# Reordering of TensorE, GpSimd and VectorE work inside the fused linear-attention and FP4 feed-forward kernel, to fill waits on the running state and bring the hidden quantisation forward

A Trainium2 kernel in raw Bass, reviewed for correctness before it was run.

## The reference

~~~python
import numpy as np
import jax
import jax.numpy as jnp
def _softmax(x, axis=-1):
    return jax.nn.softmax(x, axis=axis)
def _gelu(x):
    return jax.nn.gelu(x, approximate=True)
def _silu(x):
    return jax.nn.silu(x)
def _sigmoid(x):
    return jax.nn.sigmoid(x)
def _layernorm(x, axis=-1, eps=1e-05):
    m = jnp.mean(x, axis=axis, keepdims=True)
    v = jnp.var(x, axis=axis, keepdims=True)
    return (x - m) / jnp.sqrt(v + eps)
def _scatter_add(tgt, idx, src, axis=0):
    return tgt.at[idx].add(src)
def _segment_sum(src, seg, n):
    return jax.ops.segment_sum(src, seg, n)
kernel_name = 'mk_seq_preln_d1_jaxref_r4_5ae320'
def setup_inputs(seed: int=0):
    np.random.seed(seed)
    _w = jnp.asarray
    def _L0_attn_setup():
        import jax, jax.numpy as jnp
        import numpy as np
        B, N, DIM, H, DH = (1, 512, 256, 16, 64)
        EPS = 0.001
        def _split_heads(t):
            b, n, _ = t.shape
            return t.reshape(b, n, H, DH).transpose(0, 2, 1, 3)
        key = jax.random.key(seed)
        ks = jax.random.split(key, 6)
        x = jax.random.normal(ks[0], (B, N, DIM), dtype=jnp.float32)
        scale = 1.0 / np.sqrt(DIM)
        Wq = jax.random.normal(ks[1], (DIM, H * DH), dtype=jnp.float32) * scale
        Wk = jax.random.normal(ks[2], (DIM, H * DH), dtype=jnp.float32) * scale
        Wv = jax.random.normal(ks[3], (DIM, H * DH), dtype=jnp.float32) * scale
        Wo = jax.random.normal(ks[4], (H * DH, DIM), dtype=jnp.float32) * (1.0 / np.sqrt(H * DH))
        bo = jax.random.normal(ks[5], (DIM,), dtype=jnp.float32) * 0.01
        return {'x': x, 'Wq': Wq, 'Wk': Wk, 'Wv': Wv, 'Wo': Wo, 'bo': bo}
    _L0_attn_in = _L0_attn_setup()
    def _L0_ffn_setup():
        import jax, jax.numpy as jnp
        import numpy as np
        BLOCK = 16
        _GRID = jnp.array([0.0, 0.5, 1.0, 1.5, 2.0, 3.0, 4.0, 6.0], dtype=jnp.float32)
        _MID = jnp.array([0.25, 0.75, 1.25, 1.75, 2.5, 3.5, 5.0], dtype=jnp.float32)
        def fp4_quant_dequant(x):
            shape = x.shape
            xb = x.reshape(shape[:-1] + (shape[-1] // BLOCK, BLOCK))
            scale = jnp.max(jnp.abs(xb), axis=-1, keepdims=True) / 6.0
            scale = jnp.maximum(scale, jnp.float32(1e-12))
            xn = xb / scale
            idx = jnp.searchsorted(_MID, jnp.abs(xn))
            q = _GRID[idx] * jnp.sign(xn) * scale
            return q.reshape(shape)
        def fp4_linear(x, w):
            xq = fp4_quant_dequant(x)
            wq = fp4_quant_dequant(w)
            return jnp.einsum('bsk,nk->bsn', xq, wq)
        key = jax.random.key(seed)
        k1, k2, k3, k4 = jax.random.split(key, 4)
        H, I = (256, 704)
        x = jax.random.normal(k1, (4, 1024, H), dtype=jnp.float32)
        w_gate = jax.random.normal(k2, (I, H), dtype=jnp.float32) * 0.02
        w_up = jax.random.normal(k3, (I, H), dtype=jnp.float32) * 0.02
        w_down = jax.random.normal(k4, (H, I), dtype=jnp.float32) * 0.02
        return {'x': x, 'w_gate': w_gate, 'w_up': w_up, 'w_down': w_down}
    _L0_ffn_in = _L0_ffn_setup()
    _d = {'L0_attn_x': _L0_attn_in['x'], 'L0_attn_Wq': _L0_attn_in['Wq'], 'L0_attn_Wk': _L0_attn_in['Wk'], 'L0_attn_Wv': _L0_attn_in['Wv'], 'L0_attn_Wo': _L0_attn_in['Wo'], 'L0_attn_bo': _L0_attn_in['bo'], 'L0_ffn_w_gate': _L0_ffn_in['w_gate'], 'L0_ffn_w_up': _L0_ffn_in['w_up'], 'L0_ffn_w_down': _L0_ffn_in['w_down']}
    _x0 = _d['L0_attn_x']
    _d['L0_attn_x'] = jax.random.normal(jax.random.fold_in(jax.random.key(seed), 1), (16, 512, 256), dtype=_x0.dtype)
    del _x0
    return _d
def reference(L0_attn_x, L0_attn_Wq, L0_attn_Wk, L0_attn_Wv, L0_attn_Wo, L0_attn_bo, L0_ffn_w_gate, L0_ffn_w_up, L0_ffn_w_down):
    def _L0_attn_ref(x, Wq, Wk, Wv, Wo, bo):
        import jax, jax.numpy as jnp
        import numpy as np
        B, N, DIM, H, DH = (1, 512, 256, 16, 64)
        EPS = 0.001
        def _split_heads(t):
            b, n, _ = t.shape
            return t.reshape(b, n, H, DH).transpose(0, 2, 1, 3)
        b, n, _ = x.shape
        q = _split_heads(x @ Wq)
        k = _split_heads(x @ Wk)
        v = _split_heads(x @ Wv)
        q = jax.nn.relu(q) + EPS
        k = jax.nn.relu(k) + EPS
        k_cumsum = jnp.cumsum(k, axis=2)
        context = jnp.cumsum(jnp.einsum('bhnd,bhne->bhnde', k, v), axis=2)
        D_inv = 1.0 / jnp.einsum('bhnd,bhnd->bhn', k_cumsum, q)
        attn = jnp.einsum('bhnd,bhnde,bhn->bhne', q, context, D_inv)
        attn = attn.transpose(0, 2, 1, 3).reshape(b, n, H * DH)
        return attn @ Wo + bo
    def _L0_ffn_ref(x, w_gate, w_up, w_down):
        import jax, jax.numpy as jnp
        import numpy as np
        BLOCK = 16
        _GRID = jnp.array([0.0, 0.5, 1.0, 1.5, 2.0, 3.0, 4.0, 6.0], dtype=jnp.float32)
        _MID = jnp.array([0.25, 0.75, 1.25, 1.75, 2.5, 3.5, 5.0], dtype=jnp.float32)
        def fp4_quant_dequant(x):
            shape = x.shape
            xb = x.reshape(shape[:-1] + (shape[-1] // BLOCK, BLOCK))
            scale = jnp.max(jnp.abs(xb), axis=-1, keepdims=True) / 6.0
            scale = jnp.maximum(scale, jnp.float32(1e-12))
            xn = xb / scale
            idx = jnp.searchsorted(_MID, jnp.abs(xn))
            q = _GRID[idx] * jnp.sign(xn) * scale
            return q.reshape(shape)
        def fp4_linear(x, w):
            xq = fp4_quant_dequant(x)
            wq = fp4_quant_dequant(w)
            return jnp.einsum('bsk,nk->bsn', xq, wq)
        gate = fp4_linear(x, w_gate)
        y = fp4_linear(x, w_up)
        h = jax.nn.silu(gate) * y
        return fp4_linear(h, w_down)
    x = L0_attn_x
    x = x + _L0_attn_ref(_layernorm(x, axis=-1), L0_attn_Wq, L0_attn_Wk, L0_attn_Wv, L0_attn_Wo, L0_attn_bo)
    x = x + _L0_ffn_ref(_layernorm(x, axis=-1), L0_ffn_w_gate, L0_ffn_w_up, L0_ffn_w_down)
    return x
_drawn_inputs = setup_inputs
def setup_inputs(seed=0):
    import zlib
    import numpy as np
    out = dict(_drawn_inputs(seed))
    spreads = {}
    factors = {'L0_attn_bo': 5.269}
    for name, (base, spread) in spreads.items():
        noise = np.random.default_rng([zlib.crc32(name.encode()), seed]).standard_normal(out[name].shape)
        drawn = base * np.exp(spread * noise) if base else spread * noise
        out[name] = jnp.asarray(drawn.astype(out[name].dtype))
    for name, factor in factors.items():
        out[name] = (out[name] * factor).astype(out[name].dtype)
    return out
~~~

## The kernel before

This version passed the check below.

Parts that the change does not touch are left out, as marked.

~~~python
from contextlib import ExitStack
import concourse.bass as bass
from concourse import mybir
ALU = mybir.AluOpType
ACT = mybir.ActivationFunctionType
AX = mybir.AxisListType
F32 = mybir.dt.float32
F32R = mybir.dt.float32r
I32 = mybir.dt.int32
BF16 = mybir.dt.bfloat16
P = 128
HALF = 2
FP4_BLOCK = 16
QK_EPS = 0.001
LN_EPS = 1e-5
SCALE_FLOOR = 1e-12
SQUARE_SCALE = 2.0 ** 11 / 6.0 ** 0.5
SQUARE_SHIFT = 341.0 * 2.0 ** 14
TIE_DOWN = 1.0 - 2.0 ** -22
class Banks:
    def __init__(self, table):
        self.table = table
# ... lines 23 to 32 left out
def build_program(nc, x, Wq, Wk, Wv, Wo, bo, w_gate, w_up, w_down, out):
    SEQS, N, DIM = x.shape
    INNER = Wq.shape[1]
    FFN = w_gate.shape[0]
    DH = 64
    HEADS = INNER // DH
    PAIRS = HEADS // 2
    CHUNKS = N // P
    UNITS = CHUNKS // HALF
    ALL_CHUNKS = SEQS * CHUNKS
    ALL_HALVES = SEQS * UNITS
    KD = DIM // P
    KI = INNER // P
    KF = -(-FFN // P)
    FPAD = KF * P
    FH = FFN // 2
    VW = DH + 1
    XB, HB = DIM // FP4_BLOCK, FFN // FP4_BLOCK
    HALF_PAIRS = PAIRS // 2
    HALF_COLS = HALF_PAIRS * VW
    HQ_GROUPS = [(0, 4), (4, KF)]
# ... lines 54 to 56 left out
    with ExitStack() as ctx:
        def sb(name, shape, dt=F32):
            return ctx.enter_context(nc.sbuf_tensor(name, shape, dt))
        def sem(name):
            return ctx.enter_context(nc.semaphore(name))
# ... lines 62 to 110 left out
        banks_all = ctx.enter_context(nc.psum_tensor("bank", [P, 8, 512], F32))
# ... lines 112 to 156 left out
        def side_by_side(name, c, n):
            k = bank_of[name, c, n]
            assert bank_of[name, c, n + 1] == k + 1
            return banks_all[:, k:k + 2, 0:HALF_COLS]
        def exists(n, count):
            return 0 <= n < count
        def run_steps(step):
# ... lines 164 to 169 left out
        for c in range(CHUNKS):
            odd, update = c % 2 == 1, c < CHUNKS - 1
            keys += [("none", "c", c)] * (c == 2) + [("late_kv", c, n) for n in range(2) if c]
            keys += [("x", c, 0)] * (not odd) + [("scores", c, n) for n in range(2 if update else 4)]
            keys += [("k", c, n) for n in range(2) if update] + [("xq", c, 0)]
            keys += [("v", c, n) for n in range(2)] + [("kv", c, n) for n in range(2) if update]
# ... lines 176 to 181 left out
        QK_ORDER = [0, 4, 2, 6, 1, 5, 3, 7]
# ... lines 183 to 214 left out
        GATE_UP_JOBS = len(ffn_jobs)
        ffn_jobs += [("down", r, FFN) for r in range(KD)]
        JOBS_AT = {(0, "attend"): (0,), (0, "update"): (1,), (0, "end"): (2,), (1, "scores"): (3,),
                   (1, "project"): (4,), (1, "end"): (5,), (2, "update"): (6,), (2, "end"): (7,)}
        def jobs_at(g, place):
            return JOBS_AT.get((g, place), ())
# ... lines 221 to 224 left out
        W_BANKS = [("hq", 0, 0), ("hq", 0, 1), ("gate_up", 0, 2), ("xq", 1, 0), ("gate_up", 1, 0), ("gate_up", 1, 2),
# ... lines 226 to 255 left out
        def _(sp):
# ... lines 257 to 297 left out
            def step(b, c):
                g, u = CHUNKS * b + c, UNITS * b + c // 2
                if c % 2 == 1 and exists(u + 2, ALL_HALVES):
                    load_x(u + 2, c // 2)
                if exists(g - 3, ALL_CHUNKS):
                    sp.wait_ge(out_ready, g - 2)
                    sp.dma_start(out_chunks[g - 3], out_sb[:, c % 2, :]).then_inc(out_stored[c % 2], 16)
            run_steps(step)
            for k in range(2):
                sp.wait_ge(out_stored[k], 16 * ALL_CHUNKS // 2)
        @block.tensor
        def _(pe):
# ... lines 310 to 322 left out
            def project_v(b, c, u, t, first=0):
                for n in range(2):
# ... lines 325 to 331 left out
                    product(dst, lambda kt: xT_hi[:, kt, t, at], lambda kt: wv_hi[:, kt, cols], KD, first=True)
                    if c == "first" and not t:
                        pe.wait_ge(attn_w_ready, 2)
                    product(dst, lambda kt: xT_hi[:, kt, t, at], lambda kt: wv_lo[:, kt, cols], KD)
                    pe.wait_ge(xT_ready, 2 * u + n + 1)
                    product(dst, lambda kt: xT_lo[:, kt, t, at], lambda kt: wv_hi[:, kt, cols], KD, last=True
                            ).then_inc(v_projected, 1)
            def project_qk(b, c, u, n0, n1):
                pe.wait_ge(xT_ready, 2 * u + 2)
                for n in range(n0, n1):
# ... lines 342 to 373 left out
                    to = [banks.take(pe, ("scores", c, 2 * n + odd), b, probs_ready,
                                        lambda b, m=2 * n + odd: 4 * (CHUNKS * b + c) + m + 1) for odd in range(2)]
                    for j in (2 * n, 2 * n + 1):
                        for pair in (j, j + PAIRS // 2):
                            step = 1 + pair // (PAIRS // 2)
                            cols = slice(j % 2 * 3, j % 2 * 3 + 1 + step, step)
                            for odd in range(2):
                                rows = slice(DH * odd, DH * odd + DH)
                                dst = bank[to[odd]][key_rows(pair, False), 0:6 * DH].rearrange(
                                    "p (a t) -> p a t", t=DH)[:, cols, :]
                                pe.matmul(dst, qkT[rows, PAIRS + pair, key_cols(t, pair, False)],
                                          qkT[rows, pair, t * P:(t + 1) * P].rearrange("p (a t) -> p a t", t=DH),
                                          start=True, stop=True)
                        for pair in (j + PAIRS // 2, j):
                            for odd in range(2):
                                rows = slice(DH * odd, DH * odd + DH)
                                last = pe.matmul(bank[to[odd]][key_rows(pair, True), late_cols(pair)],
                                                 qkT[rows, PAIRS + pair, key_cols(t, pair, True)],
                                                 qkT[rows, pair, t * P + DH:(t + 1) * P], start=True, stop=True)
                    last.then_inc(scores_done, 2)
            def turn_k(b, c):
                t = c % 2
                for n in range(2):
                    k = banks.take(pe, ("k", c, n), b, k_ready, lambda b, n=n: 2 * ((CHUNKS - 1) * b + c) + n + 1)
                    for j in range(4):
                        last = pe.transpose(turn[k][:, j, :], qkT[:, PAIRS + 4 * n + j, t * P:(t + 1) * P], ident[:])
                    last.then_inc(k_turned, 1)
            def keys_by_values(c, kv, late):
                for j in range(HALF_PAIRS):
                    for n in range(2):
                        pair = j + HALF_PAIRS * n
                        rows = key_rows(pair, late)
                        for odd in range(2):
                            at = pair * P + DH * odd
                            last = pe.matmul(bank[kv[n]][DH * odd:DH * odd + DH, j * VW:(j + 1) * VW],
                                             k_tok[rows, at:at + DH], v1[c // 2][rows, c % 2, 2 * pair + odd, :],
                                             start=j == 0, stop=True, skip_group_check=True)
                return last
            def late_keys(b, c):
                kv = [banks.take(pe, ("late_kv", c, n), b, state_ready, lambda b: (CHUNKS - 1) * b + c)
                      for n in range(2)]
                keys_by_values(c - 1, kv, True).then_inc(kv_done, 1)
            def attend(b, c, g, u):
                pe.wait_ge(v_ready, 4 * (u + 1))
                v = v1[c // 2]
                def early_keys():
                    pe.wait_ge(k_ready, 2 * ((CHUNKS - 1) * b + c + 1))
                    kv = [banks.take(pe, ("kv", c, n), b, state_mid_ready, lambda b: (CHUNKS - 1) * b + c + 1)
                          for n in range(2)]
                    keys_by_values(c, kv, False).then_inc(kv_early_done, 1)
                if c == 0:
                    early_keys()
                to = [[banks.take(pe, ("av", c, 2 * half + odd), b, attn_ready,
                                  lambda b, half=half: 2 * (CHUNKS * b + c) + half + 1) for odd in range(2)]
                      for half in range(2)]
                def dst(pair, odd, late):
                    j = pair % HALF_PAIRS
                    return bank[to[pair // HALF_PAIRS][odd]][query_rows(pair, late), j * VW:(j + 1) * VW]
                def probs_by_values(pair, odd, late, first):
                    rows = key_rows(pair, late)
                    return pe.matmul(dst(pair, odd, late), probs[rows, probs_cols(pair, odd, late)],
                                     v[rows, c % 2, 2 * pair + odd, :], start=first and pair % HALF_PAIRS < 2,
                                     stop=False, skip_group_check=True)
                pe.wait_ge(probs_ready, 4 * g + 4)
                for first in (True, False):
                    if c and not first:
                        early_keys()
                    for half in range(2):
                        if not first:
                            pe.wait_ge(late_keys_done, 2 * ((CHUNKS - 1) * b + c) + half + 1)
                        for pair in range(HALF_PAIRS * half, HALF_PAIRS * (half + 1)):
                            for odd in range(2):
                                last = probs_by_values(pair, odd, first != (half != odd), first)
                        if first:
                            last.then_inc(late_keys_done, 1)
                for late in (False, True):
                    if not late and c == 0:
                        continue
                    if late:
                        pe.wait_ge(state_mid_ready, (CHUNKS - 1) * b + c + 1)
                    else:
                        pe.wait_ge(state_ready, (CHUNKS - 1) * b + c)
                    held = state_mid if late else state[:]
                    at = c % 2 * P + late * DH
                    for half in range(2):
                        for pair in range(HALF_PAIRS * half, HALF_PAIRS * (half + 1)):
                            for odd in range(2):
                                rows = slice(DH * odd, DH * odd + DH)
                                last = pe.matmul(dst(pair, odd, late), qkT[rows, pair, at:at + DH],
                                                 held[rows, pair, :], start=False, stop=late, skip_group_check=True)
                        if late:
                            last.then_inc(av_done, 1)
            def last_attend(b, c, g, u):
                pe.wait_ge(v_ready, 4 * (u + 1))
                pe.wait_ge(state_ready, (CHUNKS - 1) * (b + 1))
                v = v1[c // 2]
                to = [[banks.take(pe, ("av", c, 2 * half + odd), b, attn_ready,
                                  lambda b, half=half: 2 * (CHUNKS * b + c) + half + 1) for odd in range(2)]
                      for half in range(2)]
                def dst(pair, odd, late):
                    j = pair % HALF_PAIRS
                    return bank[to[pair // HALF_PAIRS][odd]][query_rows(pair, late), j * VW:(j + 1) * VW]
                for crossed in (True, False):
                    for j in range(HALF_PAIRS):
                        for odd in range(2):
                            pair = j + HALF_PAIRS * (crossed != (odd == 1))
                            rows = slice(DH * odd, DH * odd + DH)
                            for late in (False, True):
                                at = c % 2 * P + late * DH
                                last = pe.matmul(dst(pair, odd, late), qkT[rows, pair, at:at + DH],
                                                 state[rows, pair, :], start=j == 0, stop=False,
                                                 skip_group_check=True)
                    if crossed:
                        last.then_inc(crossed_done, 1)
                pe.wait_ge(probs_ready, 4 * g + 4)
                pe.wait_ge(crossed_done, b + 1)
                for j in range(0, HALF_PAIRS, 2):
                    for odd in range(2):
                        for pair in (j, j + 1, j + HALF_PAIRS, j + 1 + HALF_PAIRS):
                            rows = key_rows(pair, False)
                            pe.matmul(dst(pair, odd, False), probs_banks[rows, j + odd, early_cols(pair)],
                                      v[rows, c % 2, 2 * pair + odd, :],
# ... lines 496 to 526 left out
            def gate_up(b, c, g, half):
                cols = slice(half * FH, (half + 1) * FH)
                pe.wait_ge(xqT_hi_ready, g + 1)
                for s, (w_hi, w_lo, done, used) in enumerate(((wg_hi, wg_lo, gate_done, silu_ready),
# ... lines 531 to 535 left out
                    product(dst, lambda kt: xqT_hi[:, kt, :], lambda kt: w_lo[:, kt, cols], KD)
                    pe.wait_ge(xqT_ready, g + 1)
                    product(dst, lambda kt: xqT_lo[:, kt, :], lambda kt: w_hi[:, kt, cols], KD, last=True
                            ).then_inc(done, 1)
            def turn_hq(b, c, g, n):
                pe.wait_ge(hq_ready, g + 1)
                k = banks.take(pe, ("hq", c, n), b, hqT_ready, lambda b: 2 * (CHUNKS * b + c - 3) + n + 1)
                k0, k1 = HQ_GROUPS[n]
                for kt in range(k0, k1):
                    last = pe.transpose(turn[k][:, kt - k0, :], hq[:, kt * P:(kt + 1) * P], ident[:])
                last.then_inc(hq_turned, 1)
            def down(b, c, g):
                k = banks.take(pe, ("down", c, 0), b, out_ready, lambda b: CHUNKS * b + c - 2)
                dst = bank[k][:, 0:DIM]
                pe.wait_ge(hqT_hi_ready, 2 * (g + 1))
                product(dst, lambda kt: hqT_hi[:, kt, :], lambda kt: wd_hi[:, kt, :], KF, first=True)
                product(dst, lambda kt: hqT_hi[:, kt, :], lambda kt: wd_lo[:, kt, :], KF)
                pe.wait_ge(hqT_ready, 2 * (g + 1))
                product(dst, lambda kt: hqT_lo[:, kt, :], lambda kt: wd_hi[:, kt, :], KF, last=True
                        ).then_inc(down_done, 1)
            pe.wait_ge(constants_ready, 6)
            turn_x(0, "first", 0)
            pe.wait_ge(wv_hi_ready, 2)
            for t in range(HALF):
                project_v(0, "first", 0, t, 2 * t)
            pe.wait_ge(attn_w_ready, 4)
            project_qk(0, "first", 0, 0, PAIRS)
            def turn_weights(jobs):
                for job in jobs:
                    pe.wait_ge(ffn_w_quantized, job + 1)
                    for m, (blocks, *_) in enumerate(ffn_turns(ffn_jobs[job])):
                        m += first_turn_of(job)
                        k = banks.take(pe, W_BANKS[m], 0, ffn_w_ready, lambda b, m=m: m + 1)
                        for col, place in blocks:
                            last = pe.transpose(turn[k][:, place, :], hq[:, col:col + P], ident[:])
                        last.then_inc(ffn_w_turned, 1)
            def step(b, c):
                g, u = CHUNKS * b + c, UNITS * b + c // 2
                now, gated, downed = exists(g, ALL_CHUNKS), exists(g - 2, ALL_CHUNKS), exists(g - 3, ALL_CHUNKS)
                following = exists(u + 1, ALL_HALVES)
                project = c % 2 == 1 and now and following
                last = now and not following
                if c % 2 == 0 and following:
                    turn_x(b, c, u + 1)
                if last:
                    turn_xq(b, c, g - 2)
                    for n in range(2):
                        turn_hq(b, c, g - 3, n)
                if now:
                    if c:
                        late_keys(b, c)
                    if c < CHUNKS - 1:
                        scores(b, c, g, u)
                        turn_k(b, c)
                    else:
                        last_scores(b, c, g, u)
                turn_weights(jobs_at(g, "scores"))
                if gated and not last:
                    turn_xq(b, c, g - 2)
                if last:
                    down(b, c, g - 3)
                if now:
                    if following:
                        project_v(b, c, u + 1, c % 2)
                    if c < CHUNKS - 1:
                        attend(b, c, g, u)
                    else:
                        last_attend(b, c, g, u)
                turn_weights(jobs_at(g, "attend"))
                turn_weights(jobs_at(g, "update"))
                if g in (2, 3):
                    pe.wait_ge(ffn_w_ready, first_turn_of(GATE_UP_JOBS if g == 2 else len(ffn_jobs)))
                for n in range(2):
                    if project:
                        project_qk(b, c, u + 1, 2 * n, 2 * n + 2)
                    if downed and (following or not gated):
                        turn_hq(b, c, g - 3, n)
                turn_weights(jobs_at(g, "project"))
                for n in range(2):
                    if gated:
                        gate_up(b, c, g - 2, n)
                    if now:
                        turn_attn(b, c, g, n)
                if downed and gated and not now:
                    for n in range(2):
                        turn_hq(b, c, g - 3, n)
                if project:
                    project_qk(b, c, u + 1, 4, PAIRS)
                if downed and not last:
                    down(b, c, g - 3)
                if now:
                    if g == 0:
                        pe.wait_ge(wo_w_ready, 2)
                    project_out(b, c, g)
                turn_weights(jobs_at(g, "end"))
            run_steps(step)
        @block.scalar
        def _(act):
            def flat(t):
                return t.rearrange("p j t -> p (j t)")
            def evacuate_v(c, u, t, par, first=0):
                for n in range(2):
                    act.wait_ge(v_projected, 4 * u + 2 * t + n + 1)
                    act.activation(v1[par][:, t, n * 8:n * 8 + 8, 0:DH],
                                   bank[bank_of["v", c, first + n]][:].rearrange("p (h e) -> p h e", e=DH),
                                   ACT.Copy).then_inc(v_ready, 1)
            def relu_qk(c, u, n):
                m = QK_ORDER[n]
                act.wait_ge(qk_projected, PAIRS * u + n + 1)
                act.activation(flat(qkT[:, 2 * m:2 * m + 2, :]), bank[bank_of["qk", c, n]][:], ACT.Relu
                               ).then_inc(qk_relu, 1)
            def high_x(c, u):
                act.wait_ge(xT_turned, u + 1)
                to, got = xT_hi[:].rearrange("p k h t -> p (k h) t"), turn[bank_of["x", c, 0]]
                act.activation(to[:, :, 0:P], got[:], ACT.Copy).then_inc(xT_hi_ready, 1)
                act.wait_ge(xT_hi_ready, 2 * u + 1)
                act.activation(to[:, :, P:3 * DH], to[:, :, 0:DH].bitcast(F32), ACT.Copy).then_inc(xT_hi_ready, 1)
            def high_weight(n):
# ... lines 654 to 734 left out
            def step(b, c):
                g, u = CHUNKS * b + c, UNITS * b + c // 2
                now, normed = exists(g, ALL_CHUNKS), exists(g - 1, ALL_CHUNKS)
                gated, downed = exists(g - 2, ALL_CHUNKS), exists(g - 3, ALL_CHUNKS)
                following = exists(u + 1, ALL_HALVES)
                project = c % 2 == 1 and now and following
                if not now:
                    tail(b, c)
                    return
                last = not following
                def high_attn(n):
                    act.wait_ge(attn_turned, 2 * g + n + 1)
# ... lines 747 to 753 left out
                def high_xq():
                    act.wait_ge(xq_turned, g - 1)
                    act.activation(flat(xqT_hi[:]), flat(turn[bank_of["xq", c, 0]][:, 0:KD, :]),
                                   ACT.Copy).then_inc(xqT_hi_ready, 1)
                if c % 2 == 0 and following:
                    high_x(c, u + 1)
                if last:
# ... lines 761 to 769 left out
                if g == 0:
                    square_weights(3)
                if gated and not last:
                    high_xq()
                if normed:
                    act.wait_ge(ln2_shift, g)
                    act.activation(xn2[:], x2[:, (c - 1) % CHUNKS, :], ACT.Identity, bias=shift2[:],
                                   scale=rstd2[:]).then_inc(xn2_ready, 1)
                if now and following:
                    evacuate_v(c, u + 1, c % 2, 1 - c // 2)
                if normed:
                    act.wait_ge(x_scaled_ready, g)
                    act.activation(x_square[:], x_scaled[:], ACT.Square, scale=SQUARE_SCALE
                                   ).then_inc(x_square_ready, 1)
                high_ffn_weights(jobs_at(g, "attend"))
                high_ffn_weights(jobs_at(g, "update"))
                if g == 1:
                    square_weights(5)
                for n in range(2):
                    if project:
                        relu_qk(c, u + 1, 2 * n)
                        relu_qk(c, u + 1, 2 * n + 1)
                    if downed and not last:
                        high_hq(n)
                    if g == 1 and n == 1:
                        square_weights(6)
                high_ffn_weights(jobs_at(g, "project"))
                if g == 2:
                    act.wait_ge(ffn_w_quantized, len(ffn_jobs))
                for half in range(2):
                    if gated:
                        act.wait_ge(gate_done, 2 * (g - 2) + half + 1)
                        if downed:
                            act.wait_ge(hid_ready, 2 * (g - 3) + half + 1)
                        act.activation(silu[:, half, :], bank[bank_of["gate_up", c, 2 * half]][:, 0:FH],
                                       ACT.Silu).then_inc(silu_ready, 1)
                    if now:
                        high_attn(half)
                if project:
                    for n in range(4, PAIRS):
                        relu_qk(c, u + 1, n)
                if g < 2:
                    square_weights(4 if g == 0 else 7)
                if gated:
                    act.wait_ge(h_scaled_ready, g - 1)
                    act.activation(h_square[:], h_scaled[:], ACT.Square, scale=SQUARE_SCALE
                                   ).then_inc(h_square_ready, 1)
                if c % 2 == 1 and now and exists(u + 2, ALL_HALVES):
                    normalize_x(u + 2, c // 2)
                high_ffn_weights(jobs_at(g, "end"))
            run_steps(step)
        @block.gpsimd
        def _(pool):
# ... lines 823 to 859 left out
            def blocks(t, n):
                return t.rearrange("p (n k) -> p n k", k=FP4_BLOCK)
            def each(t, n):
                return t.rearrange("p (n a) -> p n a", a=1).broadcast_to([P, n, FP4_BLOCK])
            def scale_h(n):
                pool.wait_ge(h_grid_ready, n + 1)
                pool.tensor_tensor(blocks(hq[:, 0:FFN], HB), blocks(h_scaled[:], HB), each(h_scale[:], HB),
                                   ALU.mult).then_inc(hq_ready, 1)
            def scale_weights(jobs):
                for job in jobs:
                    cols = ffn_jobs[job][2]
                    nb = cols // FP4_BLOCK
                    pool.wait_ge(ffn_w_grid, 2 * job + 2)
                    if job:
                        pool.wait_ge(ffn_w_turned, first_turn_of(job))
                    pool.tensor_tensor(blocks(hq[:, 0:cols], nb), blocks(w_stage[job % 3][:, 0:cols], nb),
                                       each(w_scales[job % 4][:, 0:nb], nb), ALU.mult).then_inc(ffn_w_quantized, 1)
            def add_eps(u, n):
                at = qkT[:, 2 * QK_ORDER[n]:2 * QK_ORDER[n] + 2, :].rearrange("p j t -> p (j t)")
                pool.wait_ge(qk_relu, PAIRS * u + n + 1)
                pool.tensor_scalar(at, at, QK_EPS, 1.0, ALU.add, ALU.mult).then_inc(qk_ready, 1)
            rstd_1(0)
            rstd_1(1)
            for n in range(5):
                add_eps(0, n)
            scale_weights((0,))
            for n in range(5, PAIRS):
                add_eps(0, n)
            pool.wait_ge(bias_loaded, 16)
            add_bias(0, 0)
            def step(b, c):
                g, u = CHUNKS * b + c, UNITS * b + c // 2
                project = c % 2 == 1 and exists(g, ALL_CHUNKS) and exists(u + 1, ALL_HALVES)
                if g == 0:
                    scale_weights((1, 2))
                if exists(g - 1, ALL_CHUNKS):
                    pool.wait_ge(ln2_var, g)
                    pool.tensor_tensor(rstd2[:], var2[:], minus_half[:, 0:1], ALU.pow).then_inc(ln2_rstd, 1)
                    pool.wait_ge(ln2_rstd, g)
                    pool.tensor_tensor(shift2[:], minus_mean2[:], rstd2[:], ALU.mult).then_inc(ln2_shift, 1)
                    if g == 1:
                        scale_weights((4,))
                    pool.wait_ge(x_grid_ready, g)
                    if g >= 2:
                        pool.wait_ge(xq_turned, g - 1)
                    pool.tensor_tensor(blocks(xq[:], XB), blocks(x_scaled[:], XB), each(x_scale[:], XB),
                                       ALU.mult).then_inc(xq_ready, 1)
                    if g == 2:
                        scale_weights((7,))
                if c % 2 == 0 and exists(u + 1, ALL_HALVES):
                    add_bias(u + 1, 1 - c // 2)
                if c % 2 == 1 and exists(g - 3, ALL_CHUNKS) and g < ALL_CHUNKS - 2:
                    scale_h(g - 3)
                if g == 0:
                    scale_weights((3,))
                if project:
                    for n in range(4):
                        add_eps(u + 1, n)
                    if g == 1:
                        scale_weights((5,))
                    for n in range(4, 6):
                        add_eps(u + 1, n)
                if c % 2 == 1 and exists(u + 2, ALL_HALVES) and exists(g, ALL_CHUNKS):
                    rstd_1(u + 2)
                if project:
                    for n in range(6, PAIRS):
                        add_eps(u + 1, n)
                if g == 1:
                    scale_weights((6,))
                if exists(g - 2, ALL_CHUNKS) and (c % 2 == 1 or g >= ALL_CHUNKS - 2):
                    if g >= ALL_CHUNKS:
                        pool.wait_ge(hq_turned, 2 * (g - 2))
                    scale_h(g - 2)
            run_steps(step)
        @block.vector
        def _(dve):
            def flat(t):
                return t.rearrange("p j t -> p (j t)")
            def blocks(t):
                return t.rearrange("p (n k) -> p n k", k=FP4_BLOCK)
            def each(t, n, width):
                return t.rearrange("p (n a) -> p n a", a=1).broadcast_to([P, n, width])
            def low(dst, src, hi, sem, value, done):
                dve.wait_ge(sem, value)
                dve.tensor_tensor(dst, src, hi.bitcast(F32), ALU.subtract).then_inc(done, 1)
            def ln1_begin(u, par):
                dve.wait_ge(x_loaded[par], 16 * (u // 2 + 1))
                if u >= 1:
                    dve.wait_ge(xn_ready, u)
                for t in range(HALF):
                    last = dve.bn_stats(stats1[:, t, :], x_in[par][:, t, :])
                last.then_inc(ln1_stats, 1)
            def ln1_var_of(u):
                for t in range(HALF):
                    last = dve.bn_aggr(mv1[:, t, :], stats1[:, t, :])
# ... lines 955 to 1048 left out
            def step(b, c):
                g, u = CHUNKS * b + c, UNITS * b + c // 2
                now, normed = exists(g, ALL_CHUNKS), exists(g - 1, ALL_CHUNKS)
                gated, downed = exists(g - 2, ALL_CHUNKS), exists(g - 3, ALL_CHUNKS)
                par = c // 2
                def is_step(n):
# ... lines 1055 to 1084 left out
                def add_late():
# ... lines 1086 to 1089 left out
                    dve.tensor_tensor(held, mid, got, ALU.add).then_inc(state_ready, 1)
                def round_h(n):
                    round_end(h_scaled[:], h_square[:], h_square_ready, h_round, h_grid_ready, n)
                def normalize(half):
# ... lines 1094 to 1099 left out
                    dve.tensor_tensor(to, got[:, :, :, 0:DH], inv.broadcast_to([P, 2, HALF_PAIRS, DH]),
                                      ALU.mult).then_inc(attn_ready, 1)
                following = exists(u + 1, ALL_HALVES)
                last = now and not following
                norm = c % 2 == 1 and now and exists(u + 2, ALL_HALVES)
                def low_xq():
                    low(flat(xqT_lo[:]), flat(turn[bank_of["xq", c, 0]][:, 0:KD, :]), flat(xqT_hi[:]),
# ... lines 1107 to 1128 left out
                def residual():
# ... lines 1130 to 1132 left out
                    dve.tensor_tensor(out_sb[:, c % 2, :], bank[bank_of["down", c, 0]][:, 0:DIM],
                                      x2[:, (c - 3) % CHUNKS, :], ALU.add).then_inc(out_ready, 1)
                if not now:
                    if normed:
                        dve.wait_ge(ln2_stats, g)
# ... lines 1138 to 1146 left out
                        residual()
                        round_h(g - 2)
                    elif gated:
                        low_xq()
                        for half in range(2):
# ... lines 1152 to 1154 left out
                        for n in range(2):
                            low_hq(n)
                        round_h(g - 2)
                        residual()
                    else:
                        for n in range(2):
                            low_hq(n)
                        residual()
                    return
                if c % 2 == 0 and following:
                    low_x(c, u + 1)
                if last:
                    low_xq()
                    for n in range(2):
                        low_hq(n)
                if now and c:
                    add_late()
                if normed:
                    dve.wait_ge(ln2_stats, g)
                if now:
                    mask(0)
                if normed:
                    variance()
                if now:
                    for n in range(1, 2 if c < CHUNKS - 1 else 4):
                        mask(n)
                if is_step(0):
                    quantize_begin(3)
                if is_step(1):
                    quantize_end(4)
                    quantize_begin(5)
                if gated and not last:
                    low_xq()
                if normed:
                    begin_x()
                if is_step(1):
                    quantize_end(5)
                low_ffn_weights(jobs_at(g, "scores"))
                if last:
                    residual()
                if now and c < CHUNKS - 1:
                    add_early()
                if normed:
                    end_x()
                if downed and c % 2 == 1 and not last:
                    round_h(g - 3)
                if now:
                    normalize(0)
                    normalize(1)
                low_ffn_weights(jobs_at(g, "attend"))
                if is_step(0):
                    quantize_end(3)
                if is_step(1):
                    quantize_begin(6)
                low_ffn_weights(jobs_at(g, "update"))
                if downed and not last:
                    for n in range(2):
                        low_hq(n)
                if is_step(1):
                    quantize_end(6)
                low_ffn_weights(jobs_at(g, "project"))
                for half in range(2):
                    if gated:
                        gated_by_silu(half)
                    if now:
                        low_attn(half)
                if is_step(0):
                    quantize_begin(4)
                if is_step(1):
                    quantize_begin(7)
                if gated:
                    begin_h()
                if norm:
                    ln1_begin(u + 2, par)
                    dve.wait_ge(ln1_stats, u + 3)
                if norm:
                    ln1_var_of(u + 2)
                if gated and (c % 2 == 1 or last):
                    round_h(g - 2)
                if downed and not last:
                    residual()
                if now:
                    dve.wait_ge(wo_done, g + 1)
                    dve.wait_ge(x_bias_ready, u + 1)
                    dve.tensor_tensor(x2[:, c, :], bank[bank_of["wo", c, 0]][:, 0:DIM], x_bias[par][:, c % 2, :],
                                      ALU.add).then_inc(x2_ready, 1)
                    dve.wait_ge(x2_ready, g + 1)
                    dve.bn_stats(stats2[:], x2[:, c, :]).then_inc(ln2_stats, 1)
# ... lines 1243 to 1246 left out
_INS = ["L0_attn_x", "L0_attn_Wq", "L0_attn_Wk", "L0_attn_Wv", "L0_attn_Wo", "L0_attn_bo",
        "L0_ffn_w_gate", "L0_ffn_w_up", "L0_ffn_w_down"]
def kernel(**inputs):
# ... lines 1250 to 1255 left out
    for name in _INS:
        a = _np.ascontiguousarray(inputs[name])
        arrays[f"in_{name}"] = a
        args.append(nc.dram_tensor(f"in_{name}", a.shape, _mybir.dt.from_np(a.dtype), kind="ExternalInput").ap())
    args.append(nc.dram_tensor("out", inputs["L0_attn_x"].shape, _mybir.dt.float32, kind="ExternalOutput").ap())
# ... lines 1261 to 1264 left out
~~~

## The change

The change gives TensorE useful work while it waits for the mid-chunk state in `attend`. A `between` callback issues the first Q/K projection of the next half at chunk 1, or the transposes of the quantised hidden chunk at chunk 2, just before the wait on `state_mid_ready`. On odd chunks VectorE also rounds the older hidden chunk before it finishes the x grid, and GpSimd scales that chunk before it waits for the x grid, so `hq` is ready sooner. The order in which PSUM banks are taken and the total amount of work stay as they were.

~~~diff
--- before.py
+++ after.py
@@ -412,9 +412,9 @@
             def late_keys(b, c):
                 kv = [banks.take(pe, ("late_kv", c, n), b, state_ready, lambda b: (CHUNKS - 1) * b + c)
                       for n in range(2)]
                 keys_by_values(c - 1, kv, True).then_inc(kv_done, 1)
-            def attend(b, c, g, u):
+            def attend(b, c, g, u, between):
                 pe.wait_ge(v_ready, 4 * (u + 1))
                 v = v1[c // 2]
                 def early_keys():
                     pe.wait_ge(k_ready, 2 * ((CHUNKS - 1) * b + c + 1))
@@ -449,8 +449,9 @@
                 for late in (False, True):
                     if not late and c == 0:
                         continue
                     if late:
+                        between()
                         pe.wait_ge(state_mid_ready, (CHUNKS - 1) * b + c + 1)
                     else:
                         pe.wait_ge(state_ready, (CHUNKS - 1) * b + c)
                     held = state_mid if late else state[:]
@@ -574,8 +575,14 @@
                 now, gated, downed = exists(g, ALL_CHUNKS), exists(g - 2, ALL_CHUNKS), exists(g - 3, ALL_CHUNKS)
                 following = exists(u + 1, ALL_HALVES)
                 project = c % 2 == 1 and now and following
                 last = now and not following
+                def between():
+                    if c == 1 and project:
+                        project_qk(b, c, u + 1, 0, 1)
+                    if c == 2 and downed and following:
+                        for n in range(2):
+                            turn_hq(b, c, g - 3, n)
                 if c % 2 == 0 and following:
                     turn_x(b, c, u + 1)
                 if last:
                     turn_xq(b, c, g - 2)
@@ -597,19 +604,19 @@
                 if now:
                     if following:
                         project_v(b, c, u + 1, c % 2)
                     if c < CHUNKS - 1:
-                        attend(b, c, g, u)
+                        attend(b, c, g, u, between)
                     else:
                         last_attend(b, c, g, u)
                 turn_weights(jobs_at(g, "attend"))
                 turn_weights(jobs_at(g, "update"))
                 if g in (2, 3):
                     pe.wait_ge(ffn_w_ready, first_turn_of(GATE_UP_JOBS if g == 2 else len(ffn_jobs)))
                 for n in range(2):
                     if project:
-                        project_qk(b, c, u + 1, 2 * n, 2 * n + 2)
-                    if downed and (following or not gated):
+                        project_qk(b, c, u + 1, 2 * n + (c == 1 and n == 0), 2 * n + 2)
+                    if downed and ((following and c != 2) or not gated):
                         turn_hq(b, c, g - 3, n)
                 turn_weights(jobs_at(g, "project"))
                 for n in range(2):
                     if gated:
@@ -898,8 +905,10 @@
                     pool.wait_ge(ln2_rstd, g)
                     pool.tensor_tensor(shift2[:], minus_mean2[:], rstd2[:], ALU.mult).then_inc(ln2_shift, 1)
                     if g == 1:
                         scale_weights((4,))
+                    if c % 2 == 1 and exists(g - 3, ALL_CHUNKS) and g < ALL_CHUNKS - 2:
+                        scale_h(g - 3)
                     pool.wait_ge(x_grid_ready, g)
                     if g >= 2:
                         pool.wait_ge(xq_turned, g - 1)
                     pool.tensor_tensor(blocks(xq[:], XB), blocks(x_scaled[:], XB), each(x_scale[:], XB),
@@ -907,10 +916,8 @@
                     if g == 2:
                         scale_weights((7,))
                 if c % 2 == 0 and exists(u + 1, ALL_HALVES):
                     add_bias(u + 1, 1 - c // 2)
-                if c % 2 == 1 and exists(g - 3, ALL_CHUNKS) and g < ALL_CHUNKS - 2:
-                    scale_h(g - 3)
                 if g == 0:
                     scale_weights((3,))
                 if project:
                     for n in range(4):
@@ -1193,12 +1200,12 @@
                 if last:
                     residual()
                 if now and c < CHUNKS - 1:
                     add_early()
+                if downed and c % 2 == 1 and not last:
+                    round_h(g - 3)
                 if normed:
                     end_x()
-                if downed and c % 2 == 1 and not last:
-                    round_h(g - 3)
                 if now:
                     normalize(0)
                     normalize(1)
                 low_ffn_weights(jobs_at(g, "attend"))
~~~

## The check

The check is the build for the chip, then a run in the instruction-level simulator with its race detector on. The run must end, and the outputs must be finite and agree with the reference within bounds. The ways it can end:

A. it passes
B. a data race: two accesses to the same memory (SBUF, PSUM or DRAM) that nothing orders, a PSUM bank conflict among them
C. a semaphore race: a wait that different increments can meet, or an increment or clear that is not ordered with a wait and can change what the wait sees
D. deadlock or hang: instructions wait on each other for ever, whether the build finds the cycle, the simulator stops, or the run times out
E. NaN or inf turns up in an output or on the way
F. wrong values: finite, but they differ from the reference by more than the check allows
G. a read of memory that was never written or still holds another tile's data, or an access out of bounds
H. the build refuses the kernel: no space, an operand or instruction that the hardware rules do not allow, or a check of the builder such as low-precision accumulation
I. the chip stops the program with an error

## The review, before the run

**Order of bank takes.** At c = 1 the old sequence after `av` and `kv` was qk0, qk1, hq0, qk2, qk3, hq1. The new one is the same, because `project_qk(b, c, u + 1, 2 * n + (c == 1 and n == 0), 2 * n + 2)` skips exactly the projection that `between` issued. At c = 2 the next takes after `av` and `kv` are still hq0 and hq1. The visible part of the key list puts two v and two kv keys before them, and `attend` takes four av banks. If banks go round in that order, the previous holders are v0 and v1, which ACT frees in `evacuate_v` without needing the late half of `attend`. No new cycle appears there.

**Counts.** `qk_projected` still rises eight times per half. `turn_hq` runs once per chunk and n:
- For b = 1..14 at c = 2 it runs in `between`, and the loop is blocked by `following and c != 2`.
- At g = 62 `following` is false, and the `last` path does it as before.
- At g = 66 `not gated` still lets the loop do it.
- At g = 2 `downed` is false.

**Early `turn_hq` at c = 2.** It needs `hq_ready` ≥ g - 2. GpSimd delivers that with `scale_h(g - 2)` at the end of its preceding c = 1 step. VectorE reads those banks in `low_hq` after `normalize`, which needs the later `av_done`, and PE does not wait for `low_hq` in between. Safe.

**`round_h` and `scale_h` moved.** `round_h(g - 3)` uses `h_scaled` and `h_square`, whose square comes from ACT's previous step. `scale_h(g - 3)` overwrites `hq` after `h_grid_ready`. VectorE raises that after the previous step's `low_hq`, hence after PE's earlier transposes. `ln2_shift` is still issued first, so ACT's `xn2` and `evacuate_v` are not held up. `add_early` precedes `round_h` and needs only PE's `early_keys`. No cycle found.

**`qkT`, the place that deserves the least trust.** It is one buffer with no parity: 16 blocks of 256 tokens, Q in blocks 0–7 and K in blocks 8–15. ACT refills it in `relu_qk`, whose only wait is `act.wait_ge(qk_projected, PAIRS * u + n + 1)`. For n = 0, `QK_ORDER[0]` is 0, so ACT writes `qkT[:, 0:2, :]`: the queries of pairs 0 and 1, all 256 tokens.

Before the change, `qk_projected` was raised after every matmul of `attend`. The in-order TensorE stream therefore ordered the old query reads before the refill. Now `between()` issues `project_qk(b, c, u + 1, 0, 1)` first. Only then does PE wait on `state_mid_ready` and run the late matmuls, which read `qkT[rows, pair, at:at + DH]`.

At c = 1 with late true, `at` is 128 + 64 = 192. For pairs 0 and 1 the read is columns 192:256 of blocks 0 and 1, exactly inside ACT's write.

A transitive order would have to come from ACT's earlier waits or from PE's wait:
- ACT at c = 1 passes `k_turned`, `xq_turned` (when gated), `ln2_shift`, `v_projected` and `x_scaled_ready`, and at g = 1 also `ffn_w_turned` and `ffn_w_step`, before `relu_qk(c, u + 1, 0)`. None of them follows the late matmuls or `av_done`. `high_attn` comes later.
- VectorE raises `x_scaled_ready` in `begin_x`, before `add_early` raises `state_mid_ready`. ACT can therefore be free before PE's late wait is met.
- PE waits only for `state_mid_ready`, which does not follow the relu either, so the reverse order is not established.

The first instance is g = 1 (b = 0, u = 0, next half 1), where the threshold is 8·1 + 0 + 1 = 9. That ninth increment now precedes the late reads. It recurs at every c = 1 step. GpSimd's `add_eps(u + 1, 0)` writes the same block afterwards and is just as unordered against the reads.

If the write lands first, chunk 1's late queries are replaced by the next half's. The values would be finite but wrong, and the race detector should object first. Issuing a K block (n = 1, blocks 8 and 9) would not collide with these reads; n = 0 does.

**Other points.** No shapes, dtypes or uninitialised regions change, and each qk projection keeps its own bank.

A 3%, B 91%, C 1%, D 2%, E 0.5%, F 1.5%, G 0.5%, H 0.3%, I 0.2%.

Forecast: B

## The result

The version failed with a data race.

~~~text
RaceCondition: Single-core race (core 0)
WRITE(qkT) without proper synchronization with prior op READ(qkT) which is PE instruction #437, but this WRITE is only synchronized with PE instructions through #436.
Prior Instruction I-827 :  PE Matmult wait:S[state_mid_ready]>=2 out=[dt.float32@bank_set+263680:[[4096, 64], [1, 65]]] in=[dt.float32@probs_set+1024:[[1544, 64], [1, 65]], dt.float32@qkT_set+192:[[4096, 64], [1, 64]]] start_tensor_calc=False stop_tensor_calc=True tile_size=(64, 64) tile_position=(0, 64) 
Current Instruction I-21165 : ACT Activation wait:S[qk_projected]>=9 out=[dt.float32@qkT_set:[[4096, 128], [1, 512]]] in=[dt.float32@bank_set+3584:[[4096, 128], [1, 512]], 0, 1, 0] func=ActivationFunctionType.Relu  update:S[qk_relu]++1
~~~

## The repair

A later version passed the same check. Against the failing version:

~~~diff
--- before.py
+++ after.py
@@ -788,18 +788,20 @@
                     act.wait_ge(x_scaled_ready, g)
                     act.activation(x_square[:], x_scaled[:], ACT.Square, scale=SQUARE_SCALE
                                    ).then_inc(x_square_ready, 1)
                 high_ffn_weights(jobs_at(g, "attend"))
                 high_ffn_weights(jobs_at(g, "update"))
                 if g == 1:
                     square_weights(5)
                 for n in range(2):
                     if project:
+                        if c == 1 and n == 0:
+                            act.wait_ge(av_done, 2 * (g + 1))
                         relu_qk(c, u + 1, 2 * n)
                         relu_qk(c, u + 1, 2 * n + 1)
                     if downed and not last:
                         high_hq(n)
                     if g == 1 and n == 1:
                         square_weights(6)
                 high_ffn_weights(jobs_at(g, "project"))
                 if g == 2:
                     act.wait_ge(ffn_w_quantized, len(ffn_jobs))
~~~

## Why

**The fault.** `between()` puts a projection of the next half in front of matmuls that still read the current half's queries from `qkT`.

At c = 1 it runs `project_qk(b, c, u + 1, 0, 1)`. Then TensorE reaches `pe.wait_ge(state_mid_ready, (CHUNKS - 1) * b + c + 1)` and issues the late matmuls, which read `qkT[rows, pair, at:at + DH]`.

`qkT` has no second copy. ScalarE refills it in `relu_qk`, whose only wait of its own is `act.wait_ge(qk_projected, PAIRS * u + n + 1)`. The earlier ScalarE waits in the step do not follow the late matmuls.

Before the change every Q/K projection of the next half stood after `attend` or `last_attend` in TensorE's in-order stream. An increment of `qk_projected` therefore also meant that the old queries had been read. That meaning was implicit, and the move removed it.

**The message, counted out.**
- The reader waits for `S[state_mid_ready]>=2`. The threshold is 3b + c + 1, so b = 0, c = 1, g = 1.
- It reads `qkT_set+192`, 64 partitions by 64 columns. `at` is 1·128 + 64 = 192 and a block holds 256 columns, so this is pair 0 with odd = 0, the first late matmul.
- The writer waits for `S[qk_projected]>=9`, which is 8·1 + 0 + 1: n = 0 of half 1. `QK_ORDER[0]` is 0, so it writes blocks 0 and 1, columns 0 to 511, on all 128 partitions.
- Columns 192 to 255 lie inside that write. The late read of pair 1, at 448 to 511, does too.
- The write is synchronised "through #436" and the read is #437. This fits a last projection matmul that carries the increment directly before the first late matmul, although that increment's line is left out above.

The reads at risk are four matmuls per step: two pairs, two values of `odd`. By the code the pattern recurs at c = 1 of all 16 sequences. The message names only the first.

**The repair.** One added statement under `if c == 1 and n == 0:`, namely `act.wait_ge(av_done, 2 * (g + 1))`, stands before the first `relu_qk`.

In `attend`, `av_done` rises once per half, on the last late matmul of that half. Chunks 0 and 1 give 4 increments, which equals 2·(1 + 1) at g = 1. For later sequences the count also needs two increments from each `last_attend`, whose lines are left out; the passing run fits that.

The wait places ScalarE's write behind the reads it would overwrite, so it cures the hazard rather than only silencing the check. GpSimd's `add_eps` on the same block waits on `qk_relu`, so it comes behind the reads as well.

The remaining Q/K projections at c = 1 are still issued after `attend`, so TensorE's program order covers them. At c = 3 `between` does no projection, which is why the guard names c == 1 only. The early projection itself stays: its matmuls write a PSUM bank and do not touch `qkT`.

**Not involved.** The move of `turn_hq` at c = 2, the earlier `scale_h`, and the earlier `round_h` are unchanged by the repair, and the repaired version passes.

**Not settled.** The detector reports a missing order. It does not say whether the outputs would have been wrong. A variant whose first projection and first refill are both a K group (blocks 8 and 9 put first in the order) would avoid these reads; not run. Issuing n = 1 early without changing that order would not do: its increment would meet the wait of `relu_qk` for n = 0, which writes blocks 0 and 1. What the repair leaves of the hoped-for speed-up is not shown.

## On a chip

Yes, it could do harm: if ScalarE's Relu landed while TensorE was still waiting on `state_mid_ready`, the late matmuls would use the next half's queries for pairs 0 and 1 and give finite wrong values without an error. This rests on the code and on the Trainium skill's "Trainium Architecture — The Big Picture", which says that engines run independently and are ordered only by semaphores. How often the timing would fall that way is not shown.

## The review in hindsight

The review named the cause, the letter and the first instance. The deciding step was to ask what the moved projection's increment releases: "ACT refills it in `relu_qk`, whose only wait is `act.wait_ge(qk_projected, PAIRS * u + n + 1)`."

It then worked out that n = 0 writes blocks 0 and 1, and that the late reads at c = 1 are columns 192:256 of those blocks. The predicted threshold 9 is in the message, and the predicted g = 1 follows from its `state_mid_ready` threshold of 2.

It also closed the other way out. It looked for a transitive order through ScalarE's earlier waits and through TensorE's wait, and found none in either direction. That step separates a real race from a move that is merely suspicious.

It weighed finite wrong values against a race and expected the detector to object first, as it did. No real flaw in the argument about the fault. Its aside on n = 1 leaves out that `qk_projected` is a count, so an early n = 1 would release `relu_qk` for n = 0.

## What to carry to other kernels

When an instruction is moved earlier on an in-order engine, list everything its semaphore increment used to imply about the instructions it has overtaken. A consumer that waits on that increment may overwrite a buffer the overtaken instructions still read. Check buffers with a single copy first, and compare the exact blocks and columns of the early write with those of the late reads. If they overlap, give the writer its own wait on the last reader, as the `av_done` wait does here.
